# A change to a kernel

A Trainium2 kernel in raw Bass. Each change is traced through the code before it is run; then its result is given, and at the end why.

## The inputs

The reference program's inputs, by name, type and shape:

~~~text
L0_attn_a_x: float32 [2, 2048, 128]
L0_attn_a_Wq: float32 [128, 128]
L0_attn_a_bq: float32 [128]
L0_attn_a_Wk: float32 [128, 128]
L0_attn_a_bk: float32 [128]
L0_attn_a_Wv: float32 [128, 128]
L0_attn_a_bv: float32 [128]
L0_attn_a_Wo: float32 [128, 128]
L0_attn_a_bo: float32 [128]
L0_attn_b_W_up: float32 [128, 128]
L0_attn_b_W_v: float32 [128, 128]
L0_attn_b_W_proj: float32 [128, 128]
L0_attn_b_identity: float32 [128]
L0_attn_b_W_scan_raw: float32 [128, 128]
L0_ffn_Wg: float32 [128, 16]
L0_ffn_w1: float32 [16, 128, 512]
L0_ffn_w2: float32 [16, 512, 128]
~~~

## The kernel

This version passes the check below. Parts that the changes do not touch are left out, as marked.

~~~python
import concourse.bass as bass
from concourse import mybir
from contextlib import ExitStack
fp32 = mybir.dt.float32
bf16 = mybir.dt.bfloat16
i32 = mybir.dt.int32
ALU = mybir.AluOpType
ACT = mybir.ActivationFunctionType
AX = mybir.AxisListType
P = 128
B, T, D = 2, 2048, 128
N = B * T
H = 16
HD = D // H
NT = N // P
EPS = 1e-5
MASKED = -1e30
LEAST = -3e38
SPREAD = (3.4445, -4.7750, 2.0315)
SETTLE = (15 / 8, -10 / 8, 3 / 8)
E_ = 16
F = 512
CAP = (N + E_ - 1) // E_
ROW = D + 4
IDENTITY, GATE, MEAN, RSTD = range(D, ROW)
QUARTERS = 4
JQ = NT // QUARTERS
KEPT = E_ // 2
# ... lines 29 to 34 stand in the diff
    def then(self, instruction):
        self.n += 1
        instruction.then_inc(self.semaphore, 1)
        self.engine.wait_ge(self.semaphore, self.base + self.n)
def stage_semaphores(nc, cx, prefix):
    taken = []
    cx.callback(nc.all_engine_barrier)
    cx.callback(nc.clear_and_free_semaphores, taken)
    def take(name):
        taken.append(nc.alloc_semaphore(name=prefix + name))
        return taken[-1]
    return take
def finish_stats(nc, steps, st, tmp, mean, var):
    mean_a, m2_a, mean_b, m2_b = st[:, :, 1], st[:, :, 2], st[:, :, 4], st[:, :, 5]
    s, d, m2, dd = (tmp[:, k, :] for k in range(4))
    nc.vector.tensor_tensor(s, mean_a, mean_b, ALU.add)
    nc.vector.tensor_tensor(m2, m2_a, m2_b, ALU.add)
    steps.then(nc.vector.tensor_tensor(d, mean_a, mean_b, ALU.subtract))
    steps.then(nc.vector.tensor_tensor(dd, d, d, ALU.mult))
    nc.vector.tensor_scalar(mean, s, 0.5, None, ALU.mult)
    steps.then(nc.vector.tensor_scalar(m2, m2, 1.0 / D, EPS, ALU.mult, ALU.add))
    return nc.vector.scalar_tensor_tensor(out=var, in0=dd, scalar=0.25, in1=m2, op0=ALU.mult, op1=ALU.add)
def project(nc, c, x, Wq, bq, Wk, bk, Wv, bv, Wo, bo, Wscan, Wg, q_parts, k_parts):
    CH = 512
    NCH = N // CH
    TC = CH // P
    NB = NT // B
    with ExitStack() as cx:
        def sb(name, shape, dt=fp32):
            return cx.enter_context(nc.sbuf_tensor(name, shape, dt))
        def ps(name, shape=(P, CH)):
            return cx.enter_context(nc.psum_tensor(name, list(shape), fp32))
        sem = stage_semaphores(nc, cx, "project_")
        W_nat = sb("W_nat", [P, 4, D])
        W_T = sb("W_T", [P, 3, D])
        bias_cols = sb("bias_cols", [P, 2])
        bv_rows = sb("bv_rows", [P, D])
        st = sb("st", [P, NT, 6])
        tmp = sb("tmp", [P, 4, NT])
        mean, var, std, rstd = (sb(n, [P, NT]) for n in ("mean", "var", "std", "rstd"))
        centred = [sb(f"centred{u}", [P, TC, D]) for u in range(2)]
        xn = [sb(f"xn{u}", [P, TC, D]) for u in range(2)]
        xnT = [sb(f"xnT{u}", [P, CH]) for u in range(2)]
        full = [sb(f"full{u}", [P, 2, CH]) for u in range(2)]
        rest = [sb(f"rest{u}", [P, 2, CH]) for u in range(2)]
        parts = [sb(f"parts{k}", [P, 2, 3, CH], bf16) for k in range(4)]
        squares = sb("squares", [P, D])
        norm = sb("norm", [P, 3])
        ones = sb("ones_f", [P, P])
        Wg_nat = sb("Wg_nat", [P, E_])
        bo_col = sb("bo_col", [P, 1])
        bo_wide = sb("bo_wide", [P, P])
        bo_gate = sb("bo_gate", [P, E_])
        psT, psG = ps("psT"), ps("psG")
        psQK = [[ps(f"psQK{u}{a}") for a in range(2)] for u in range(2)]
        psV = [ps(f"psV{u}") for u in range(2)]
        x_loaded = [sem(f"x_loaded{b}") for b in range(B)]
# ... lines 92 to 105 left out
        def _(sp):
# ... lines 107 to 116 left out
            sp.dma_start(bv_rows[:], bv.rearrange("(a d) -> a d", a=1).broadcast_to([P, D])).then_inc(b_loaded, 16)
            sp.dma_start(c.bo_rows[:], bo.rearrange("(a d) -> a d", a=1).broadcast_to([P, D])).then_inc(b_loaded, 16)
# ... lines 119 to 128 left out
        def _(pool):
            for t, value in ((c.ident, 0.0), (c.ident_b, 0.0), (c.causal, 0.0), (c.select, 0.0),
# ... lines 131 to 133 left out
            for m in (c.ident, c.ident_b):
# ... lines 135 to 154 left out
            def normalise(ch, u):
# ... lines 156 to 158 left out
                nc.gpsimd.tensor_tensor(centred[u][:], c.X[sl], mean[sl].unsqueeze(2).broadcast_to([P, TC, D]),
                                        ALU.subtract).then_inc(centred_done, 1)
                pool.wait_ge(centred_done, ch + 1)
                nc.gpsimd.tensor_tensor(xn[u][:], centred[u][:], rstd[sl].unsqueeze(2).broadcast_to([P, TC, D]),
# ... lines 163 to 174 left out
        def _(dve):
            dve.sem_inc(v_done, 2)
# ... lines 177 to 197 left out
            with dve.Fori(0, NCH // 4) as it:
                for k in range(4):
# ... lines 200 to 212 left out
                    nc.vector.tensor_tensor(c.V[:, :, bass.ds(ch, 1), :, :].rearrange("p h c i d -> p (c i) h d"),
                                            psV[u][:].rearrange("p (i h d) -> p i h d", i=TC, h=H),
                                            bv_rows[:].rearrange("p (h d) -> p h d", h=H).unsqueeze(1)
                                            .broadcast_to([P, TC, H, HD]), ALU.add).then_inc(v_done, 1)
# ... lines 217 to 221 left out
            nc.vector.tensor_tensor(c.X_gate[:], psG[:].rearrange("p (t e) -> p t e", e=E_),
                                    std[:].unsqueeze(2).broadcast_to([P, NT, E_]), ALU.mult).then_inc(gate_made, 1)
# ... lines 224 to 229 left out
            nc.vector.tensor_tensor(c.X_gate[:], c.X_gate[:], bo_gate[:].unsqueeze(1).broadcast_to([P, NT, E_]), ALU.add)\
# ... lines 231 to 234 left out
        def _(act):
            act.sem_inc(xT_copied, 2)
            act.sem_inc(full_done, 4)
            act.sem_inc(rest_done, 4)
# ... lines 239 to 263 left out
        def _(pe):
            pe.sem_inc(xT_in_psum, 2)
            pe.sem_inc(v_in_psum, 2)
            pe.sem_inc(lo_pool, 2)
            for k in range(4):
                pe.sem_inc(stored[k], 32)
# ... lines 270 to 309 left out
def constants(nc, cx, c):
# ... lines 311 to 313 left out
    c.ident_b = sb("ident_b", [P, P], bf16)
    c.X = sb("X", [P, NT, D])
# ... lines 316 to 320 left out
    c.X_gate = sb("X_gate", [P, NT, E_])
    c.front = sb("front", [P, NT * D])
    c.A_out = c.front[:].rearrange("p (i s d) -> p i s d", i=NT // B, s=B * H)
    c.v2 = c.front[:].rearrange("p (c j d) -> p c j d", c=SC, j=CW)
    c.weight = sb("weight", [P, NT, E_])
    c.token = sb("token", [P, NT])
    c.trash = sb("trash", [P, NT])
# ... lines 328 to 340 left out
def attend(nc, c, q_parts, k_parts, max_dram, dispatched, w1):
    NH = B * H
    NQ = T // P
    G = 4
    QW = T // G
    SCALE = HD ** -0.5
    R = 3
# ... lines 348 to 351 left out
    GP = G // 2
# ... lines 353 to 355 left out
    for g in range(G):
        kts, diagonal_kts = list(range(4 * g)), list(range(4 * g, 4 * g + 4))
        tiles = [(i, ck) for ck in range(g) for i in range(4 * g, 4 * g + 4)]
        diagonal_tiles = [(i, g) for i in range(4 * g + 3, 4 * g - 1, -1)]
        for count in DIAGONALS[g]:
            for own, below, order in ((kts, diagonal_kts, STEPS), (tiles, diagonal_tiles, MAXES)):
                batch = [own.pop(0) for _ in range(4 - count)] + [below.pop(0) for _ in range(count)]
                order += [(g, kt) for kt in batch] if order is STEPS else batch
    NS = len(STEPS)
    NBATCH = NS // 4
    MIDDLE = 2
    GROUP_END = {g: sum(4 * f + 4 for f in range(g + 1)) // 4 - 1 for g in range(G)}
# ... lines 368 to 376 left out
    with ExitStack() as cx:
# ... lines 378 to 381 left out
        sem = stage_semaphores(nc, cx, "attend_")
# ... lines 383 to 396 left out
        ps_max = [ps(f"ps_max{u}") for u in range(R)]
# ... lines 398 to 436 left out
        def _(sp):
# ... lines 438 to 454 left out
            def blank_slots(s):
                sp.dma_start(dispatched[bass.ds(s * BLANK, BLANK), :].rearrange("(p j) w -> p j w", p=P),
                             c.blank[:].unsqueeze(1).broadcast_to([P, BLANK // P, ROW])).then_inc(blanked, 16)
# ... lines 458 to 485 left out
        def _(pool):
# ... lines 487 to 498 left out
            def prepare_expert_layers():
# ... lines 500 to 502 left out
                nc.gpsimd.iota(c.weight[:], pattern=[[0, NT], [-1, E_]], base=E_, channel_multiplier=0,
                               allow_small_or_imprecise_dtypes=True).then_inc(moe_made, 1)
                for t, base in ((c.token, 0), (c.trash, 2 * N)):
                    nc.gpsimd.iota(t[:], pattern=[[P, NT]], base=base, channel_multiplier=1,
# ... lines 507 to 511 left out
            def add_output_bias(first):
                tiles = slice(first, first + BIAS_TILES)
                nc.gpsimd.tensor_tensor(c.X[:, tiles, :], c.X[:, tiles, :],
                                        c.bo_rows[:].unsqueeze(1).broadcast_to([P, BIAS_TILES, D]), ALU.add)
# ... lines 516 to 522 left out
            def normalise(s, p):
                pool.wait_ge(inv_done, s)
                nc.gpsimd.tensor_tensor(c.A_out[:, :, bass.ds(s - 1, 1), :].rearrange("p i s d -> p i (s d)"),
                                        raw[p][:, :, 0:HD], inv[p][:].unsqueeze(2).broadcast_to([P, NQ, HD]), ALU.mult)\
                  .then_inc(normalised, 1)
            def section(s, j, r, p, exp, nxt):
# ... lines 529 to 538 left out
                if 0 < s <= NT // BIAS_TILES:
# ... lines 540 to 546 left out
        def _(dve):
            dve.sem_inc(max_reduced, AHEAD)
# ... lines 549 to 555 left out
            def section(s, j, r, p, exp, nxt):
                first = s <= 0
                r1 = (r + 1) % R
                for k, (i, ck) in enumerate(MAXES if nxt else []):
                    dve.wait_ge(max_scored, (s + 1) * NS + (k + 1))
                    scores, out = ps_max[(k + r1) % R], chunk_max[r1][:, i, ck:ck + 1]
# ... lines 562 to 577 left out
        def _(act):
            act.preload_act_table_set("natural_log_exp_and_others")
            act.sem_inc(normalised, 2)
# ... lines 581 to 624 left out
        def _(pe):
# ... lines 626 to 634 left out
            def score_for_max(s, j, r, p, k):
# ... lines 636 to 639 left out
                last = nc.tensor.matmul(ps_max[(k + r) % R][:, 0:w], Q[r][rows, i * P:(i + 1) * P],
# ... lines 641 to 643 left out
            def mask_scores(r, p, k, half):
# ... lines 645 to 647 left out
                last = nc.tensor.matmul(ps_s[(k + r) % R][:, q0:q0 + HALF], c.causal[rows, 0, half, :], c.ident_b[rows, rows],
# ... lines 649 to 651 left out
            def mask_for_max(r, p, k, half):
                k0 = MAXES[k][0] % 4 * P + half * HALF
                rows = rows_of(p, HALF)
                last = nc.tensor.matmul(ps_max[(k + r) % R][:, k0:k0 + HALF], c.causal[rows, 1, half, :],
                                        c.ident_b[rows, rows], start=False, stop=half == 1)
# ... lines 657 to 681 left out
                    if nxt:
                        mask_for_max(r1, 1 - p, k, half)
            def products(s, r, n):
                g = STEPS[4 * n][0]
                odd = g % 2 == 1
                first, last_batch = (any(STEPS[4 * n + q][1] == kt for q in range(4)) for kt in (0, 4 * g + 3))
                if first and not odd:
                    wait(pe, o_copied, s * GP + g // 2)
                if n == 0:
                    pe.wait_ge(v_staged, s + 1)
                pe.wait_ge(exp_done, s * NS + 4 * (n + 1))
                cols = slice(0, 32) if odd else slice(VW, VW + 32)
                for q in range(4):
                    kt = STEPS[4 * n + q][1]
                    q0 = max(0, kt - 4 * g) * P if n else 0
                    src = probs[:, n % 3 * 4 + q, q0:] if n else probs0[:, q, :]
                    last = nc.tensor.matmul(ps_o[32 * q:32 * q + 32, q0:], Vp[r][:, kt, cols], src,
                                            start=first and not odd, stop=last_batch and odd)
                last.then_inc(pv_done, 1)
            def combine(s, gp, tiles, misc):
                pe.wait_ge(o_copied, s * GP + (gp + 1))
                wait(pe, misc_read, misc)
                for t in tiles:
                    last = nc.tensor.matmul(comb5[:, gp, :, t, :], O_sb[gp][:, t * P:(t + 1) * P],
                                            c.select[:].rearrange("p (o w) -> p o w", o=2), start=True, stop=True)
                if t == 3:
                    last.then_inc(combined, 1)
            def turn_rows(s, r, f, misc):
                pe.wait_ge(neg_max_split, s * 4 + 2 * (f + 1))
                wait(pe, misc_read, misc)
                nc.tensor.transpose(rows_ps, neg_max_b[r][:, f].rearrange("p a i -> p (a i)"), c.ident_b[:])\
                  .then_inc(rows_in_psum, 1)
            def between(s, j, r, k, exp, nxt):
                first = s == 0
                j1, r1 = following(j, r)
                def misc(name):
                    return reads(s, name, nxt)
                if not exp:
                    if k == TURN_FIRST:
                        turn_rows(0, 0, 0, 0)
                    return
                if k == TURN_SECOND:
                    turn_rows(s, r, 1, misc("rows1"))
                    if not first:
                        products(s - 1, (r - 1) % R, NBATCH - 1)
                elif k % 4 == MIDDLE:
                    products(s, r, k // 4 - 1)
                if k in COMBINE_LAST and not first:
                    combine(s - 1, GP - 1, range(0, 2) if k == COMBINE_LAST[0] else range(2, 4), misc("comb"))
                if k == TURN_FIRST and nxt:
                    turn_rows(s + 1, r1, 0, misc("rows0"))
                if k in COMBINE_FIRST:
                    combine(s, 0, range(0, 2) if k == COMBINE_FIRST[0] else range(2, 4), misc("end"))
            def section(s, j, r, p, exp, nxt):
                for k in range(NS):
                    scores(s, j, r, p, k, exp, nxt)
# ... lines 738 to 744 stand in the diff
    NCH = J // TC
# ... lines 746 to 752 stand in the diff
            return cx.enter_context(nc.sbuf_tensor(f"{name}_{n}", shape, dt))
        def ps(n, shape):
            return cx.enter_context(nc.psum_tensor(f"{name}_{n}", shape, fp32))
        sem = stage_semaphores(nc, cx, f"{name}_")
        st = sb("st", [P, J, 6])
        tmp = sb("tmp", [P, 4, J])
        var, log_var = (sb(n, [P, J]) for n in ("var", "log_var"))
        aT = [sb(f"aT{u}", [P, TC * P]) for u in range(2)]
        rows = sb("rows", [P, J, ROW])
        x = rows[:, :, 0:D]
        rstd = rows[:, :, RSTD]
        best = sb("best", [P, J])
        work = sb("work", [P, J, E_])
        expd = sb("expd", [P, J, E_])
        rank = sb("rank", [P, J])
        onehot = sb("onehot", [P, J + 1, E_])
        totals = [sb(f"totals{q}", [P, E_, JQ]) for q in range(QUARTERS)]
        earlier = [sb(f"earlier{q}", [P, E_, JQ]) for q in range(QUARTERS)]
        place = sb("place", [P, J, E_])
        small = sb("small", [P, 4, J])
        slot_i = sb("slot_i", [P, J], i32)
        w1_sb = sb("w1", [P, E_ - KEPT, F])
        w2_sb = sb("w2", [P, E_, FT, D])
        d_sb = sb("d", [P, J, ROW])
        to_row = [sb(f"to_row{u}", [P, S2], i32) for u in range(2)]
        dT = [t[:, 0:CAP] for t in aT]
        xs = [sb(f"xs{k}", [P, S2, D]) for k in range(3)]
        y = [sb(f"y{u}", [P, S2, D]) for u in range(2)]
        hT = [c.front[:, u * FT * CAP:(u + 1) * FT * CAP].rearrange("p (f s) -> p f s", f=FT) for u in range(2)]
        A_pol, Y_pol, Z_pol = aT[0][:, CAP:CAP + D], aT[0][:, CAP + D:], aT[1][:, CAP:CAP + D]
        polar_ident = {step: sb(f"polar_ident{k}", [P, D]) for k, step in enumerate(dict.fromkeys(polar_steps))}
        psD = [ps(f"psD{u}", [P, 512]) for u in range(2)]
        psH = [ps(f"psH{u}", [P, 1024]) for u in range(2)]
        psY = [ps(f"psY{u}", [P, 512]) for u in range(2)]
        psT = [t[:, 0:TC * P] for t in psH]
        logits = [psH[q % 2][:, 512:512 + JQ * E_].rearrange("p (j e) -> p j e", e=E_) for q in range(QUARTERS)]
        counts = psD[1][:].rearrange("p (j e) -> p j e", e=E_)
        polar_ps = [psD[u][:, CAP:] for u in range(2)]
        made, filled = sem("made"), sem("filled")
        a_in_psum, aT_copied, a_out_in_psum, x_ready = (
            sem(n) for n in ("a_in_psum", "aT_copied", "a_out_in_psum", "x_ready"))
        stats, steps_done = sem("stats"), sem("steps")
# ... lines 795 to 801 stand in the diff
            sem(n) for n in ("d_in_psum", "d_copied", "h_in_psum", "h_act", "h_dve", "y_in_psum", "y_done", "ids_done"))
        y_sent = [sem(f"y_sent{u}") for u in range(2)]
        polar_made, A_in_psum, A_copied, AA_in_psum, Z_done, Y_done, S_in_psum, S_copied = (
            sem(n) for n in ("polar_made", "A_in_psum", "A_copied", "AA_in_psum", "Z_done", "Y_done", "S_in_psum",
                             "S_copied"))
        block = cx.enter_context(nc.Block())
        def wait(engine, semaphore, value):
            if value > 0:
                engine.wait_ge(semaphore, value)
        def quarter(q):
            return slice(q * JQ, (q + 1) * JQ)
        def chunks_of(q):
            return range(q * CQ, (q + 1) * CQ)
        def load_of(e):
            return e if e < 2 else e // 2 + 1
        @block.sync
        def _(sp):
            for e in range(0, E_, 2):
                sp.dma_start(w2_sb[:, e:e + 2, :, :].rearrange("p e f m -> p (e f) m"),
                             w2[e:e + 2, :, :].rearrange("e (f p) m -> p (e f) m", p=P)).then_inc(w_loaded, 16)
            for e in range(KEPT, E_, 2):
                sp.dma_start(w1_sb[:, e - KEPT:e - KEPT + 2, :], w1[e:e + 2, :, :].rearrange("e m f -> m e f"))\
                  .then_inc(w_loaded, 16)
            for q in range(QUARTERS):
                sp.wait_ge(x_ready, (q + 1) * CQ)
                sp.dma_start(routed.rearrange("(j p) d -> p j d", p=P)[:, quarter(q), :], x[:, quarter(q), :])\
                  .then_inc(filled, 16)
            sp.wait_ge(scattered, 16 * J)
            for e in (0, 1, *range(2, E_, 2)):
                more = 1 if e < 2 else 2
                sp.dma_start(d_sb[:, e * S2:(e + more) * S2, :],
                             dispatched[first_row + e * CAP:first_row + (e + more) * CAP, :]
                             .rearrange("(s p) w -> p s w", p=P)).then_inc(d_loaded[load_of(e)], 16)
            if follow is not None:
                for u in range(2):
                    sp.wait_ge(y_sent[u], E_ // 2 * S2 * 16)
                follow(sp)
        @block.gpsimd
        def _(pool):
            nc.gpsimd.memset(onehot[:, 0, :], 0.0).then_inc(made, 1)
            nc.gpsimd.tensor_copy(rows[:, :, IDENTITY], c.token[:]).then_inc(made, 1)
            for step in polar_ident:
                nc.gpsimd.tensor_scalar(polar_ident[step][:], c.ident[:], step[0], None, ALU.mult).then_inc(polar_made, 1)
            pool.wait_ge(made, 2)
            for q in range(QUARTERS):
                pool.wait_ge(x_ready, (q + 1) * CQ)
                pool.wait_ge(rstd_ready, q + 1)
                pool.wait_ge(slots_ready, 2 * (q + 1))
# ... lines 850 to 855 stand in the diff
                for s in range(S2):
                    pool.wait_ge(y_done, e * S2 + s + 1)
                    row_of = bass.IndirectOffsetOnAxis(ap=to_row[e % 2][:, s:s + 1], axis=0)
                    sent = pool.indirect_dma_start(routed, row_of, y[e % 2][:, s, :], None, bounds_check=N - 1,
                                                   oob_is_err=False)
                    sent.then_inc(y_sent[e % 2], 16)
            for u in range(2):
                pool.wait_ge(y_sent[u], E_ // 2 * S2 * 16)
        @block.vector
        def _(dve):
            steps = Steps(dve, steps_done)
            def choose(q):
                tiles = quarter(q)
                per_token = [P, JQ, E_]
                dve.wait_ge(logits_in_psum, (q + 1) * CQ)
                if q:
                    dve.wait_ge(exp_done, q)
                steps.then(nc.vector.tensor_tensor(expd[:, tiles], logits[q], c.X_gate[:, tiles], ALU.add))
                steps.then(nc.vector.tensor_reduce(best[:, tiles], expd[:, tiles], axis=AX.X, op=ALU.max))
                best_b = best[:, tiles].unsqueeze(2).broadcast_to(per_token)
                steps.then(nc.vector.tensor_tensor(work[:, tiles], expd[:, tiles], best_b, ALU.is_equal))
                nc.vector.tensor_tensor(expd[:, tiles], expd[:, tiles], best_b, ALU.subtract)
                steps.then(nc.vector.tensor_tensor(work[:, tiles], work[:, tiles], c.weight[:, tiles], ALU.mult))
                steps.then(nc.vector.tensor_reduce(rank[:, tiles], work[:, tiles], axis=AX.X, op=ALU.max))
                nc.vector.tensor_tensor(onehot[:, 1 + q * JQ:1 + (q + 1) * JQ, :], c.weight[:, tiles],
                                        rank[:, tiles].unsqueeze(2).broadcast_to(per_token), ALU.is_equal)\
                  .then_inc(chosen, 1)
            def statistics(q):
                tiles = quarter(q)
                for ch in chunks_of(q):
                    part = slice(ch * TC, (ch + 1) * TC)
                    dve.wait_ge(a_out_in_psum, ch + 1)
                    nc.vector.tensor_tensor(x[:, part, :], psY[ch % 2][:].rearrange("p (i d) -> p i d", d=D),
                                            c.X[:, part, :], ALU.add).then_inc(x_ready, 1)
                    dve.wait_ge(x_ready, ch + 1)
                    for j in range(ch * TC, (ch + 1) * TC):
                        nc.vector.bn_stats(st[:, j:j + 1, :], x[:, j:j + 1, :]).then_inc(stats, 1)
                dve.wait_ge(stats, (q + 1) * JQ)
                finish_stats(nc, steps, st[:, tiles, :], tmp[:, :, tiles], rows[:, tiles, MEAN], var[:, tiles])\
                  .then_inc(var_ready, 1)
            def assign(q):
                tiles = quarter(q)
                mine = onehot[:, 1 + q * JQ:1 + (q + 1) * JQ, :]
                dve.wait_ge(counted, q + 1)
                if q:
                    steps.then(nc.vector.tensor_tensor(totals[q][:, :, 0], totals[q][:, :, 0], earlier[q - 1][:, :, JQ - 1],
                                                       ALU.add))
                steps.then(nc.vector.tensor_tensor_scan(out=earlier[q][:].rearrange("p e j -> p (e j)"),
                                                        data0=c.restart[:].rearrange("p e j -> p (e j)"),
                                                        data1=totals[q][:].rearrange("p e j -> p (e j)"), initial=0.0,
                                                        op0=ALU.mult, op1=ALU.add))
                steps.then(nc.vector.tensor_tensor(place[:, tiles], counts[:, tiles],
                                                   earlier[q][:].rearrange("p e j -> p j e"), ALU.add))
                dve.wait_ge(rstd_ready, q + 1)
                nc.vector.tensor_tensor(expd[:, tiles], expd[:, tiles],
                                        rstd[:, tiles].unsqueeze(2).broadcast_to([P, JQ, E_]), ALU.mult).then_inc(scaled, 1)
# ... lines 912 to 922 left out
                nc.vector.tensor_copy(slot_i[:, tiles], dest).then_inc(slots_ready, 1)
                dve.wait_ge(exp_done, q + 1)
                steps.then(nc.vector.tensor_reduce(total, work[:, tiles], axis=AX.X, op=ALU.add))
                nc.vector.reciprocal(rows[:, tiles, GATE], total).then_inc(slots_ready, 1)
# ... lines 927 to 937 left out
            def polar(i):
                if i >= len(polar_steps):
                    return
                _, b, a2 = polar_steps[i]
                dve.wait_ge(polar_made, len(polar_ident))
                dve.wait_ge(A_copied, i + 1)
                nc.vector.scalar_tensor_tensor(out=Z_pol, in0=A_pol, scalar=b, in1=polar_ident[polar_steps[i]][:],
# ... lines 945 to 949 left out
            for i in range(early):
# ... lines 951 to 953 left out
            for e in range(E_):
# ... lines 955 to 958 left out
                if e == 0:
                    polar(early)
# ... lines 961 to 965 left out
                polar(early + e + 1)
                dve.wait_ge(y_in_psum, e + 1)
                for s in range(S2):
                    own, gate = d_sb[:, e * S2 + s, 0:D], d_sb[:, e * S2 + s, GATE:GATE + 1]
                    gated = nc.vector.scalar_tensor_tensor(out=y[u][:, s, :], in0=psY[u][:, s * D:(s + 1) * D],
# ... lines 971 to 973 left out
        def _(act):
# ... lines 975 to 1013 left out
            for i in range(early):
# ... lines 1015 to 1018 left out
            for e in range(E_):
                i = early + e
# ... lines 1021 to 1028 left out
                                     ACT.Relu)\
                  .then_inc(h_act, 1)
                if i in beside_experts:
                    copy_pair(i)
        @block.tensor
        def _(pe):
            def turn_source(q):
                for ch in chunks_of(q):
                    if ch >= 2:
                        pe.wait_ge(aT_copied, ch - 1)
                    for i in range(TC):
                        last = nc.tensor.transpose(psT[ch % 2][:, i * P:(i + 1) * P], source(ch * TC + i), c.ident[:])
                    last.then_inc(a_in_psum, 1)
            def gate(q):
                if q >= 2:
                    pe.wait_ge(chosen, q - 1)
                for ch in chunks_of(q):
                    pe.wait_ge(aT_copied, ch + 1)
                    first = ch % CQ * TC
                    for i in range(TC):
                        last = nc.tensor.matmul(logits[q][:, first + i, :], aT[ch % 2][:, i * P:(i + 1) * P], c.W_gate[:],
                                                start=True, stop=True)
                    last.then_inc(logits_in_psum, 1)
            def project(q):
                for ch in chunks_of(q):
                    if ch >= 2:
                        pe.wait_ge(x_ready, ch - 1)
                    for i in range(TC):
                        last = nc.tensor.matmul(psY[ch % 2][:, i * D:(i + 1) * D], aT[ch % 2][:, i * P:(i + 1) * P],
                                                c.W_out[:], start=True, stop=True)
                    last.then_inc(a_out_in_psum, 1)
            def count(q):
                mine = slice(q * JQ * E_, (q + 1) * JQ * E_)
                pe.wait_ge(chosen, q + 1)
                nc.tensor.matmul(psD[0][:, mine], c.ones[:], onehot[:, q * JQ:(q + 1) * JQ, :]
                                 .rearrange("p j e -> p (j e)"), start=True, stop=True).then_inc(counts_in_psum, 1)
                nc.tensor.matmul(psD[1][:, mine], c.up_to[:], onehot[:, 1 + q * JQ:1 + (q + 1) * JQ, :]
                                 .rearrange("p j e -> p (j e)"), start=True, stop=True).then_inc(counts_in_psum, 1)
            pe.wait_ge(made, 1)
            turn_source(0)
            for q in range(QUARTERS):
                gate(q)
                project(q)
                if q + 1 < QUARTERS:
                    turn_source(q + 1)
                count(q)
            pe.wait_ge(slots_ready, 2 * QUARTERS)
            def square(i):
                wait(pe, S_copied, i)
                nc.tensor.matmul(polar_ps[i % 2][:, 0:D], c.S[:, 0, :], c.S[:, 0, :], start=True, stop=True)\
                  .then_inc(A_in_psum, 1)
            def square_again(i):
                pe.wait_ge(A_copied, i + 1)
                nc.tensor.matmul(polar_ps[i % 2][:, 0:D], A_pol, A_pol, start=True, stop=True).then_inc(AA_in_psum, 1)
            def next_pair(i):
                pe.wait_ge(Y_done, i + 1)
                nc.tensor.matmul(polar_ps[i % 2][:, 0:D], c.S[:, 1, :], Y_pol, start=True, stop=True)
# ... lines 1086 to 1093 stand in the diff
                pe.wait_ge(xs_ready, e + 1)
                if e >= 2:
                    pe.wait_ge(d_copied, e - 1)
                    if early + e - 2 in beside_experts:
                        pe.wait_ge(S_copied, early + e - 1)
                for s in range(S2):
                    last = nc.tensor.transpose(psD[e % 2][:, s * P:(s + 1) * P], xs[e % 3][:, s, :], c.ident[:])
                last.then_inc(d_in_psum, 1)
            def up(e):
                pe.wait_ge(d_copied, e + 1)
                if e >= 2:
                    pe.wait_ge(h_act, e - 1)
                    pe.wait_ge(h_dve, e - 1)
                i = early + e
                if i in beside_experts:
                    square(i)
                own = c.w1[:, e, :] if e < KEPT else w1_sb[:, e - KEPT, :]
                for f in range(FT):
                    if f == FT // 2 and i in beside_experts:
                        square_again(i)
                    last = nc.tensor.matmul(psH[e % 2][:, f * CAP:(f + 1) * CAP], own[:, f * P:(f + 1) * P],
                                            dT[e % 2], start=True, stop=True)
                    if f % 2:
                        last.then_inc(h_in_psum, 1)
                if i in beside_experts:
                    next_pair(i)
            def down(e):
                pe.wait_ge(h_act, e + 1)
                pe.wait_ge(h_dve, e + 1)
                if e >= 2:
                    pe.wait_ge(y_done, (e - 1) * S2)
                for s in range(S2):
                    for f in range(FT):
                        last = nc.tensor.matmul(psY[e % 2][:, s * D:(s + 1) * D], hT[e % 2][:, f, s * P:(s + 1) * P],
                                                w2_sb[:, e, f, :], start=f == 0, stop=f == FT - 1)
                last.then_inc(y_in_psum, 1)
            pe.wait_ge(w_loaded, 16 * (E_ + E_ - KEPT) // 2)
            turn(0)
            turn(1)
            up(0)
            for e in range(E_):
                if e + 2 < E_:
                    turn(e + 2)
                if e + 1 < E_:
                    up(e + 1)
                down(e)
LANES = 4
W_LANE = D // LANES
SHIFTS = [1 << k for k in range(T.bit_length() - 1)]
RMS_EPS = 1e-8
SHIFT_MOVES = 4
def scan_tensors(nc, cx, c):
    def sb(name, shape, dt=fp32):
        return cx.enter_context(nc.sbuf_tensor(name, shape, dt))
    c.q = sb("q", [P, SC, CW, D])
    c.L = [sb(f"L{ch}", [P, CW, D]) for ch in range(SC)]
# ... lines 1150 to 1154 left out
    sem = stage_semaphores(nc, cx, "scan_items_")
# ... lines 1156 to 1160 left out
def shift_in(sp, c, ch, shift):
    left, own = c.L[ch], c.q[:, ch]
    first = ch % (SC // B) == 0
    before = None if first else c.q[:, ch - 1]
# ... lines 1165 to 1170 left out
    else:
        n = shift // P
        moves = []
        for rows in (slice(0, P // 2), slice(P // 2, P)):
            source = c.ident_rows[rows].unsqueeze(1).broadcast_to([P // 2, n, D])
# ... lines 1176 to 1181 left out
    for to, source in moves:
        sp.dma_start(to, source).then_inc(c.l_loaded[ch], 16)
def lane_product(nc, c, ch, l):
    return nc.gpsimd.tensor_tensor(
        c.lane_products[ch % 2][:, l].rearrange("p (j m) d -> p j m d", m=LANES),
        c.L[ch][:, :, l * W_LANE:(l + 1) * W_LANE].unsqueeze(2).broadcast_to([P, CW, LANES, W_LANE]),
# ... lines 1188 to 1191 left out
def scan_inputs(nc, c, W_up, W_v, W_proj, identity):
    with ExitStack() as cx:
# ... lines 1194 to 1197 left out
        sem = stage_semaphores(nc, cx, "scan_inputs_")
        W_nat = sb("Wb_nat", [P, 3, D])
        W_T = sb("Wb_T", [P, 2, D])
        st = sb("st_b", [P, NT, 6])
        tmp = sb("tmp_b", [P, 4, NT])
        mean, var, log_var, rstd, std, shift = (
            sb(n, [P, NT]) for n in ("mean_b", "var_b", "log_var_b", "rstd_b", "std_b", "shift_b"))
        psT, psQ, psV = ps("psT_b"), ps("psQ_b"), ps("psV_b")
        psG = cx.enter_context(nc.psum_tensor("psG_b", [P, NT * E_], fp32))
# ... lines 1207 to 1217 left out
        def _(sp):
            for m, w in enumerate((W_up, W_v, W_proj)):
                sp.dma_start(W_nat[:, m, :], w).then_inc(w_loaded, 16)
            sp.dma_start(c.ident_rows[:], identity.rearrange("(a d) -> a d", a=1).broadcast_to([P, D]))\
# ... lines 1222 to 1227 left out
        def _(pool):
# ... lines 1229 to 1234 left out
        def _(dve):
# ... lines 1236 to 1269 left out
            nc.vector.tensor_tensor(c.X_gate[:], psG[:].rearrange("p (t e) -> p t e", e=E_),
                                    std[:].unsqueeze(2).broadcast_to([P, NT, E_]), ALU.mult).then_inc(gate_made, 1)
# ... lines 1272 to 1274 left out
        def _(act):
# ... lines 1276 to 1314 left out
        def _(pe):
# ... lines 1316 to 1345 left out
def scan(nc, c):
    LA, LW, CE = LANES, W_LANE, CW * D
    NS = len(SHIFTS)
    G = NS * SC
# ... lines 1350 to 1353 left out
    with ExitStack() as cx:
# ... lines 1355 to 1358 left out
        sem = stage_semaphores(nc, cx, "scan_")
# ... lines 1360 to 1371 left out
        psU, psS = ps("psU", CE // 2), ps("psS", CE // 2)
        scores = psS[:, P:2 * P].rearrange("p (r m) -> p r m", m=LA)
        part_done, x_new, gated = sem("part_done"), sem("x_new"), sem("gated")
# ... lines 1375 to 1382 left out
        def chunks(engine, section):
# ... lines 1384 to 1388 left out
            for k in range(LAG):
                section(G + k, NS, k, False)
# ... lines 1391 to 1393 left out
        def reached(g, lag):
            return not isinstance(g, int) or 0 <= g - lag < G
        @block.sync
        def _(sp):
            for s in range(NS - 1):
                for ch in range(SC):
                    sp.wait_ge(x_new, s * SC + ch + 1)
                    shift_in(sp, c, ch, SHIFTS[s + 1])
        @block.gpsimd
        def _(pool):
# ... lines 1404 to 1411 left out
            for ch in range(SC):
                pool.wait_ge(x_new, G - SC + ch + 1)
# ... lines 1414 to 1416 left out
        def _(dve):
            def section(g, s, ch, head):
# ... lines 1419 to 1423 left out
                if reached(g, 3):
                    dve.wait_ge(rs_done, g - 2)
                    nc.vector.tensor_tensor(psZ[:].rearrange("p (r d) -> p r d", d=LW),
                                            psZ[:].rearrange("p (r d) -> p r d", d=LW),
                                            rs[:].rearrange("p j l -> p (j l)").unsqueeze(2)
                                            .broadcast_to([P, ROWS, LW]), ALU.mult).then_inc(z_done, 1)
                    dve.wait_ge(z_done, g - 2)
                    nc.vector.tensor_tensor(c.q[:, (ch - 3) % SC].rearrange("p j d -> p (j d)"), psZ[:],
                                            c.L[(ch - 3) % SC][:].rearrange("p j d -> p (j d)"), ALU.add)\
                      .then_inc(x_new, 1)
                if reached(g, 1):
# ... lines 1435 to 1437 left out
                    nc.vector.tensor_tensor(shifted[:], scores, best[:].unsqueeze(2).broadcast_to([P, LA * CW, LA]),
# ... lines 1439 to 1444 left out
                    for half in range(2):
                        rows = slice(half * ROWS // 2, (half + 1) * ROWS // 2)
                        dve.wait_ge(v_in_psum, (g - 1) * 2 + (half + 1))
                        nc.vector.tensor_tensor(weighted[v][:, rows],
                                                expd[:, :, rows].rearrange("p l r -> p r l").unsqueeze(3)
                                                .broadcast_to([P, ROWS // 2, LA, LW]),
                                                psV[:, half * CE // 2:(half + 1) * CE // 2]
                                                .rearrange("p (r d) -> p r d", d=LW).unsqueeze(2)
                                                .broadcast_to([P, ROWS // 2, LA, LW]), ALU.mult).then_inc(weighed, 1)
# ... lines 1454 to 1460 left out
            dve.wait_ge(x_new, G)
        @block.scalar
        def _(act):
            def section(g, s, ch, head):
# ... lines 1465 to 1469 left out
                def copy_u(half):
                    cols = slice(half * CE // 2, (half + 1) * CE // 2)
                    act.wait_ge(u_in_psum, g * 2 + (half + 1))
                    nc.scalar.activation(c.UT[u][:, cols], psU[:], ACT.Copy).then_inc(uT_copied, 1)
# ... lines 1474 to 1509 left out
        def _(pe):
            def section(g, s, ch, head):
                u, v = ch % 2, 1 - ch % 2
                def sum_scores():
                    pe.wait_ge(p_done, g)
                    products = lane_products[v][:].rearrange("p l r d -> p (l r) d")
                    for d in range(PART, LW):
                        nc.tensor.matmul(psS[:, 0:P], products[:, :, d], c.ident[:], start=d == PART, stop=False,
                                         is_transpose=True)
                    pe.wait_ge(part_done, g)
                    nc.tensor.matmul(psS[:, 0:P], part_scores[:], c.ident[:], start=False, stop=True, is_transpose=True)\
                      .then_inc(sT_in_psum, 1)
                def turn_scores():
                    pe.wait_ge(sT_copied, g)
                    wait(pe, shifted_done, g - 1)
                    nc.tensor.transpose(psS[:, P:2 * P], scores_T[:], c.ident[:]).then_inc(s_in_psum, 1)
                def sum_z(tiles):
                    for j in tiles:
                        for m in range(LA):
                            last = nc.tensor.matmul(psZT[:, j * P:(j + 1) * P], weighted[u][:, j * LA + m, :, :].rearrange("p l d -> p (l d)"), c.ident[:],
                                                    start=m == 0, stop=m == LA - 1, is_transpose=True)
                    if tiles[-1] in (HC - 1, CW - 1):
                        last.then_inc(zT_in_psum, 1)
                def turn_z(half):
                    pe.wait_ge(zT_copied, (g - 2) * 2 + (half + 1))
                    for j in range(half * HC, (half + 1) * HC):
                        last = nc.tensor.transpose(psZ[:, j * D:(j + 1) * D], zT[:, j * P:(j + 1) * P], c.ident[:])
                    last.then_inc(z_in_psum, 1)
                def sum_u(half):
                    wait(pe, uT_copied, g * 2 + half)
                    for j in range(half * HC, (half + 1) * HC):
                        for k, t in enumerate((c.L[ch][:, j, :], c.q[:, ch, j, :])):
                            last = nc.tensor.matmul(psU[:, j % HC * P:(j % HC + 1) * P], t, c.ident[:], start=k == 0,
                                                    stop=k == 1, is_transpose=True)
                    last.then_inc(u_in_psum, 1)
                if reached(g, 1):
                    sum_scores()
                if reached(g, 2):
                    pe.wait_ge(weighed, g * 2 - 2)
                    wait(pe, zT_copied, (g - 2) * 2)
                    sum_z(range(0, HC // 2))
                if reached(g, 1):
                    turn_scores()
                if reached(g, 2):
                    sum_z(range(HC // 2, HC))
                    sum_z(range(HC, CW))
                if head:
                    pe.wait_ge(c.l_loaded[ch], s * (16 * SHIFT_MOVES) + 16 * SHIFT_MOVES)
                    sum_u(0)
                if reached(g, 2):
                    wait(pe, x_new, g - 2)
                    turn_z(0)
                    turn_z(1)
                if head:
                    sum_u(1)
                if head:
                    for half in range(2):
                        wait(pe, weighed, g * 2 + (half - 1))
                        pe.wait_ge(uT_copied, g * 2 + (half + 1))
                        for j in range(half * HC, (half + 1) * HC):
                            last = nc.tensor.matmul(psV[:, j * D:(j + 1) * D], c.UT[u][:, j * P:(j + 1) * P],
# ... lines 1571 to 1576 stand in the diff
    max_dram = nc.dram_tensor("max_rows_dram", [2, NT // B, P], bf16).ap()
    dispatched = nc.dram_tensor("dispatched", [3 * N, ROW], fp32).ap()
    routed = nc.dram_tensor("routed", [N, D], fp32).ap()
    class Shared:
        pass
    c = Shared()
    with ExitStack() as cx:
        constants(nc, cx, c)
        with ExitStack() as cx_attention:
            attention_tensors(nc, cx_attention, c)
            project(nc, c, x, Wq, bq, Wk, bk, Wv, bv, Wo, bo, W_scan_raw, Wg, q_parts, k_parts)
            attend(nc, c, q_parts, k_parts, max_dram, dispatched, w1)
        def heads_of(t):
            b, i = divmod(t, NT // B)
            return c.A_out[:, i, b * H:(b + 1) * H, :].rearrange("p h d -> p (h d)")
        with ExitStack() as cx_scan:
            scan_semaphores(nc, cx_scan, c)
            moe(nc, c, "m0", heads_of, w1, w2, dispatched, 0, routed, POLAR, lambda sp: load_tokens(sp, c, routed))
            scan_tensors(nc, cx_scan, c)
            scan_inputs(nc, c, W_up, W_v, W_proj, identity)
            scan(nc, c)
        moe(nc, c, "m1", lambda t: c.v2[:, t // CW, t % CW, :], w1, w2, dispatched, N, out, [])
_INS = ["L0_attn_a_x", "L0_attn_a_Wq", "L0_attn_a_bq", "L0_attn_a_Wk", "L0_attn_a_bk", "L0_attn_a_Wv", "L0_attn_a_bv",
        "L0_attn_a_Wo", "L0_attn_a_bo", "L0_attn_b_W_up", "L0_attn_b_W_v", "L0_attn_b_W_proj", "L0_attn_b_identity",
        "L0_attn_b_W_scan_raw", "L0_ffn_Wg", "L0_ffn_w1", "L0_ffn_w2"]
def kernel(**inputs):
    import numpy as _np
    import concourse.bacc as _bacc
    from concourse import mybir as _mybir
    from concourse.bass_utils import run_bass_kernel_spmd as _run
    nc = _bacc.Bacc("TRN2", target_bir_lowering=False, num_devices=1)
    arrays, args = {}, []
    for name in _INS:
        a = _np.ascontiguousarray(inputs[name])
        if name == "L0_attn_a_x":
            a = a.reshape(N, D)
        arrays[f"in_{name}_dram"] = a
        args.append(nc.dram_tensor(f"in_{name}_dram", a.shape, _mybir.dt.from_np(a.dtype), kind="ExternalInput").ap())
    out = nc.dram_tensor("out_0_dram", (N, D), fp32, kind="ExternalOutput").ap()
    hybrid_layer(nc, *args, out)
    r = _run(nc, [arrays], core_ids=[0])
    return r.results[0]["out_0_dram"].reshape(B, T, D)
~~~

## The check

Each version is built for the chip and then run in the instruction-level simulator with its race detector on. The run must end, and the outputs must be finite and agree with the reference within bounds. A version can fail by a data race, a semaphore race, a deadlock, NaN or inf, wrong values, a read of memory that it has not written, or a refusal by the build. The simulator fills memory that was never written with NaN and refuses most reads of bytes that still belong to an earlier tile.

## Change 1, to the kernel above

~~~diff
--- before.py
+++ after.py
@@ -29,6 +29,10 @@
 SC = 4
 CW = N // SC // P
 POLAR = [SPREAD] * 13 + [SETTLE] * 3
+def keep_busy(nc, c, bank, count):
+    for _ in range(count):
+        nc.tensor.matmul(bank[:, 0:512], c.ident_b[:], c.ident_b[:].unsqueeze(1).broadcast_to([P, 4, P]),
+                         start=True, stop=True)
 class Steps:
     def __init__(self, engine, semaphore, base=0):
         self.engine, self.semaphore, self.base, self.n = engine, semaphore, base, 0
@@ -738,7 +742,9 @@
                     between(s, j, r, k, exp, nxt)
             sections(section)
             products(NH - 1, (NH - 1) % R, NBATCH - 1)
+            keep_busy(nc, c, ps_max[0], 3)
             combine(NH - 1, GP - 1, range(4), reads(NH - 1, "end", False))
+            keep_busy(nc, c, ps_max[0], 5)
 def moe(nc, c, name, source, w1, w2, dispatched, first_row, routed, polar_steps, follow=None):
     J = NT
     TC = 4
@@ -746,7 +752,8 @@
     CQ = NCH // QUARTERS
     S2 = CAP // P
     FT = F // P
-    early = 6 if polar_steps else 0
+    NEARLY = (J - 6, J - 4, J - 2)
+    early = 4 if polar_steps else 0
     beside_experts = range(early, len(polar_steps))
     with ExitStack() as cx:
         def sb(n, shape, dt=fp32):
@@ -795,7 +802,7 @@
         var_ready, var_log, rstd_ready = (sem(n) for n in ("var_ready", "var_log", "rstd_ready"))
         xs_ready, logits_in_psum = sem("xs_ready"), sem("logits_in_psum")
         chosen, scaled, exp_done, counts_in_psum, counted = (sem(n) for n in ("chosen", "scaled", "exp_done", "counts_in_psum", "counted"))
-        slots_ready, scattered = sem("slots_ready"), sem("scattered")
+        slots_ready, scattered, nearly_scattered = (sem(n) for n in ("slots_ready", "scattered", "nearly_scattered"))
         w_loaded = sem("w_loaded")
         d_loaded = [sem(f"d_loaded{k}") for k in range(E_ // 2 + 1)]
         d_in_psum, d_copied, h_in_psum, h_act, h_dve, y_in_psum, y_done, ids_done = (
@@ -850,6 +857,8 @@
                 for j in range(q * JQ, (q + 1) * JQ):
                     pool.indirect_dma_start(dispatched, bass.IndirectOffsetOnAxis(ap=slot_i[:, j:j + 1], axis=0),
                                             rows[:, j, :], None).then_inc(scattered, 16)
+                    if j in NEARLY:
+                        pool.sem_inc(nearly_scattered, 1)
             pool.wait_ge(filled, 16 * QUARTERS)
             for e in range(E_):
                 pool.wait_ge(ids_done, e + 1)
@@ -1086,8 +1095,17 @@
                 nc.tensor.matmul(polar_ps[i % 2][:, D:], Y_pol, c.S[:, 1, :], start=True, stop=True).then_inc(S_in_psum, 1)
             for i in range(early):
                 square(i)
+                keep_busy(nc, c, psY[1], 1)
                 square_again(i)
+                keep_busy(nc, c, psY[1], 1)
                 next_pair(i)
+                keep_busy(nc, c, psY[1], 1)
+            if not early:
+                for k in range(len(NEARLY)):
+                    pe.wait_ge(nearly_scattered, k + 1)
+                    keep_busy(nc, c, psY[1], 6)
+                pe.wait_ge(scattered, 16 * NT)
+                keep_busy(nc, c, psY[1], 8)
             def turn(e):
                 if e < 2:
                     wait(pe, S_copied, early)
@@ -1571,6 +1589,10 @@
                                                     c.S[:, 0, :], start=True, stop=True)
                         last.then_inc(v_in_psum, 1)
             chunks(pe, section)
+            pe.wait_ge(x_new, G - 1)
+            keep_busy(nc, c, psU, 18)
+            pe.wait_ge(x_new, G)
+            keep_busy(nc, c, psU, 6)
 def hybrid_layer(nc, x, Wq, bq, Wk, bk, Wv, bv, Wo, bo, W_up, W_v, W_proj, identity, W_scan_raw, Wg, w1, w2, out):
     q_parts = nc.dram_tensor("q_parts", [3, P, N], bf16).ap()
     k_parts = nc.dram_tensor("k_parts", [3, P, N], bf16).ap()
~~~

### Trace

1. Hunks in order.
 - `keep_busy` helper: `count` matmuls, stationary `c.ident_b[:]`, moving `c.ident_b` broadcast to [P, 4, P], output `bank[:, 0:512]`, `start=True, stop=True`, no increment.
 - `attend`, PE tail: 3 and 5 such matmuls into `ps_max[0]`, around the last `combine`.
 - `moe`: `NEARLY = (26, 28, 30)`; `early` goes from 6 to 4.
 - New semaphore `nearly_scattered`.
 - Pool: `pool.sem_inc(nearly_scattered, 1)` after three of the scatters.
 - PE in `moe`: fillers into `psY[1]` in the early polar loop; with no early steps, waits on `nearly_scattered` and `scattered` with fillers.
 - `scan`, PE tail: waits on `x_new` at G-1 and G, fillers into `psU`.

2. Operand legality. `c.ident_b` is bf16 [128, 128], allocated in `constants`, whose stack `cx` spans all stages. Pool fills it in `project` (`for m in (c.ident, c.ident_b)`), and PE already reads it in `turn_rows` and the masks. Stationary has 128 columns and moving has 4*128 = 512. The output is 512 fp32 = 2048 bytes, exactly one bank, which the Trainium skill allows for one matmul. The zero-step middle dim is a free dim, so partitions still come from dim 0. The output is written as 2D and the moving operand as 3D; both hold 512 elements per partition. Whether the builder compares dims or counts is not printed, and the Trainium skill does not say. This stays a small residual risk.

3. Do the fillers in `attend` overwrite something still unread? DVE reads `ps_max[(k + r1) % R]` when reducing the maxima for head s+1. The last such reads serve head NH-1. PE's `turn_rows` for that head waits `neg_max_split >= s * 4 + 2 * (f + 1)`, and with s = NH-1, f = 1 that is the full count of the head. The split values come from those maxima, so the reductions are over before PE reaches its tail. PE then also waits for `exp_done` at (NH-1)*NS + 4*NBATCH in the last `products`. No `mask_for_max` or `score_for_max` follows, since the last section has no `nxt`. `ps_max[0]` has no reader left. Its width is allocated in left-out lines, but `mask_for_max` writes up to column 3*128+64+64 = 512, so 512 columns exist.

4. Does `combine` lose data to the fillers? It writes `comb5`, and `ps_max` is a separate tensor written under other handshakes. `start=True` clears bits only in the filler's own bank, and no accumulation group is open there: the masks closed theirs with `stop=half == 1`. The three fillers before `combine` add no wait.

5. The five trailing fillers carry no increment. Can they be in flight when the next stage takes that bank? The next PSUM user of a reallocated bank is PE itself in `moe`; MATMULs start and complete in program order per the tensor-engine page of the Trainium skill. DVE and ACT read those banks only after a later PE matmul's increment, such as `a_in_psum` or `a_out_in_psum`, which therefore covers the fillers. The SBUF they read, `c.ident_b`, is not reallocated. That ordering settles the printed users.

6. `early = 4` in m0. `polar_steps` has 16 entries, so `beside_experts` is 4..15, taken by e = 0..11 as i = 4+e. Bank parity: `polar_ps[i % 2]` and `psD[e % 2]` agree because 4 is even, as 6 was. First trip: `turn(0)` and `turn(1)` wait `S_copied >= 4`, met by the four early steps. `turn(2)`: early+0 = 4 is beside, so it waits `S_copied >= 5`, from step 4 run in `up(0)`. Middle: `turn(7)` waits for 10, produced by step 9 in `up(5)`. Last: `turn(13)` has early+11 = 15, waits for 16, produced in `up(11)`, already issued. `turn(14)` has 16, not beside, and needs no wait.

7. Could the extra two beside steps deadlock DVE? DVE at e calls `polar(early + e + 1)`, then waits `y_in_psum >= e + 1`. Polar step 5 at e = 0 needs `A_copied >= 6`, whose square is in `up(1)`, and PE issues `up(1)` before `down(0)`. At e = 10, `polar(15)` pairs with `up(11)` before `down(10)`. At e = 11, `polar(16)` returns. ACT's expert loop uses `i = early + e` with `copy_pair(i)` for the same range, and its early loop is `range(early)`. The remaining bodies are left out. `A_pol` and `Y_pol` sit past CAP = 256 in `aT[0]`, `Z_pol` in `aT[1]`, disjoint from `dT`.

8. Is `psY[1]` free for fillers in the early loop? Its previous writer is `project`, its reader the DVE add in `statistics` for odd chunks, ending with chunk 7. PE passes `pe.wait_ge(slots_ready, 2 * QUARTERS)` = 8 first. `assign(3)` makes those increments after `rstd_ready >= 4`, which follows `var_ready` of quarter 3, which follows the `x_ready` waits on each chunk. So the reads are complete. Next use is `down(1)`, same engine, with `start=f == 0`; DVE reads only after `y_in_psum >= 2`. No overlap is left.

9. Fillers between `square(i)` and `square_again(i)` touch neither `psD` nor `aT`, and increments remain attached to the original matmuls. No count shifts.

10. m1 waits. Pool reaches q = 3 with j = 24..31; `sem_inc` follows j = 26, 28, 30, totalling 3. PE waits for 1, 2, 3. Does the increment claim a landed scatter? It is a sequencer increment on Pool, so it says nothing about completion; PE uses it only to pace fillers that read `c.ident_b`, so no data depends on it. `scattered` totals 32*16 = 512, and `16 * NT` = 512. Pool's scatters wait on `made`, `x_ready`, `rstd_ready` and `slots_ready`, already fulfilled without further PE work, so no cycle forms.

11. In m0 `nearly_scattered` is incremented three times and never waited on. It is taken through `sem`, hence cleared with the stage; Pool runs much further, to its `y_sent` waits, before the block ends. In m1 it is a fresh allocation. Only one engine increments it, with sequencer increments in program order, so no ambiguous wait appears.

12. `scan` tail. CE = 8*128 = 1024, so `psU` has 512 columns: one bank. Its readers are the ACT copies; before the last V matmuls PE waits `uT_copied >= g * 2 + (half + 1)`, which for g = G-1, half = 1 is 2G, every copy. No later section has `head`, so `psU` is idle. G = 11*4 = 44: `x_new` gets one increment per g with `reached(g, 3)`, total 44, and DVE itself ends with `dve.wait_ge(x_new, G)`. The last increments need `turn_z` at g = G+1, issued inside `chunks` before the new waits. Waits for 43 and 44 are met. The six closing fillers resemble step 5: m1's PE work queues behind them.

13. Weighing. No certain fault was found. The riskiest access is the filler write to `psY[1]` straight after the gate phase, closed by `pe.wait_ge(slots_ready, 2 * QUARTERS)`. Residual doubts are the 2D output against the 3D moving operand and the left-out ACT lines for `early`. The forecast is that the version will pass.

Verdict before the run: it passes the check (chance of passing: 86 in 100).

### Result

The version passed the check.

## Why change 1 passed

A near version failed with a semaphore race:

~~~text
SemaphoreRace: PE (I-22854) waits for semaphore $119 m1_scattered >= 416, which can be met by Pool (I-21900) (incremented it to 16), Pool (I-21903) (incremented it to 32), Pool (I-21906) (incremented it to 48), Pool (I-21909) (incremented it to 64), Pool (I-21912) (incremented it to 80), Pool (I-21915) (incremented it to 96), Pool (I-21918) (incremented it to 112), Pool (I-21921) (incremented it to 128), Pool (I-21927) (incremented it to 144), Pool (I-21930) (incremented it to 160), Pool (I-21933) (incremented it to 176), Pool (I-21936) (incremented it to 192), Pool (I-21939) (incremented it to 208), Pool (I-21942) (incremented it to 224), Pool (I-21945) (incremented it to 240), Pool (I-2194 [cut]
~~~

From that version to this one:

~~~diff
--- before.py
+++ after.py
@@ -753,4 +753,5 @@
     S2 = CAP // P
     FT = F // P
+    NEARLY = (J - 6, J - 4, J - 2)
     early = 4 if polar_steps else 0
     beside_experts = range(early, len(polar_steps))
@@ -802,5 +803,5 @@
         xs_ready, logits_in_psum = sem("xs_ready"), sem("logits_in_psum")
         chosen, scaled, exp_done, counts_in_psum, counted = (sem(n) for n in ("chosen", "scaled", "exp_done", "counts_in_psum", "counted"))
-        slots_ready, scattered = sem("slots_ready"), sem("scattered")
+        slots_ready, scattered, nearly_scattered = (sem(n) for n in ("slots_ready", "scattered", "nearly_scattered"))
         w_loaded = sem("w_loaded")
         d_loaded = [sem(f"d_loaded{k}") for k in range(E_ // 2 + 1)]
@@ -857,4 +858,6 @@
                     pool.indirect_dma_start(dispatched, bass.IndirectOffsetOnAxis(ap=slot_i[:, j:j + 1], axis=0),
                                             rows[:, j, :], None).then_inc(scattered, 16)
+                    if j in NEARLY:
+                        pool.sem_inc(nearly_scattered, 1)
             pool.wait_ge(filled, 16 * QUARTERS)
             for e in range(E_):
@@ -1099,6 +1102,6 @@
                 keep_busy(nc, c, psY[1], 1)
             if not early:
-                for tiles in range(NT - 6, NT, 2):
-                    pe.wait_ge(scattered, 16 * tiles)
+                for k in range(len(NEARLY)):
+                    pe.wait_ge(nearly_scattered, k + 1)
                     keep_busy(nc, c, psY[1], 6)
                 pe.wait_ge(scattered, 16 * NT)
~~~

The easiest place to break is the pacing of `keep_busy` by the m1 scatters. Each scatter is an indirect DMA with `.then_inc(scattered, 16)`, and Pool has several in flight on that one semaphore. Nothing orders the scatters that such a wait does not count after the wait or after those it counts, so a wait below the total can be met by different sets of scatters.

The near version did this with `pe.wait_ge(scattered, 16 * tiles)`; its first wait is 16 * 26 = 416. The message names `m1_scattered >= 416` and lists many Pool increments, to 16, 32, 48 and so on, that can meet it.

Here PE waits on `nearly_scattered` instead, raised by `pool.sem_inc(nearly_scattered, 1)` after j = 26, 28 and 30. Pool runs those three increments in program order, so each value 1, 2, 3 has one maker. The wait left on `scattered` is `16 * NT` = 512, the sum of all 32 scatters, which only all of them can meet.

The new count tells that scatters were issued, not landed. That suffices, since the paced fillers read only `c.ident_b`; SP still loads `dispatched` after its own `16 * J` wait.

The deciding rule comes from the message; the Trainium skill's DMA page agrees, warning that DMAs sharing a semaphore can fill each other's counts.

On a chip. No chip run of this version is shown, and a pass in the simulator leaves that open.

The trace in hindsight. The forecast was right. Step 10 decided it: three single increments for waits 1 to 3, 32*16 = 512 for the full wait, and fillers with no dependent data. Step 11 adds that one engine makes the increments. Neither asks why a partial wait on `scattered` would have been refused; the closing step named `psY[1]` as riskiest.



Step 3 rested on a guess: its 64s assume a value of `HALF` that is not printed. Steps 3, 7 and 8 also lean on left-out DVE and ACT lines. The pass settles for the build the 2D output against a 3D moving operand, left open in step 2.

To carry over. When a wait is added on a semaphore that several DMAs in flight increment, check whether its value is the full total of the increments that are not ordered after the wait or after the increments it counts; for any other partial count, used only for pacing, check that a separate semaphore is raised in order by the issuing engine and that no data depends on it.
